# A change to a kernel

A Trainium2 kernel in raw Bass. Each change is traced through the code before it is run; then its result is given, and at the end why.

## The inputs

From the reference program:

~~~python
kernel_name = 'mk_seq_postln_d1_jaxref_r4_981e43'
~~~

The reference program's inputs, by name, type and shape:

~~~text
L0_attn_x: float32 [32, 512, 256]
L0_attn_W_attn: float32 [256, 512]
L0_attn_b_attn: float32 [512]
L0_attn_W_k2: float32 [256, 256]
L0_attn_b_k2: float32 [256]
L0_attn_W_proj: float32 [256, 256]
L0_attn_b_proj: float32 [256]
L0_ffn_router_indices: int32 [512, 2]
L0_ffn_routing_weights: float32 [512, 8]
L0_ffn_gate_up_proj: float32 [8, 256, 512]
L0_ffn_gate_up_proj_bias: float32 [8, 512]
L0_ffn_down_proj: float32 [8, 256, 256]
L0_ffn_down_proj_bias: float32 [8, 256]
~~~

## The kernel

This version passes the check below. Parts that the changes do not touch are left out, as marked.

~~~python
from contextlib import ExitStack
import numpy as np
import concourse.bass as bass
from concourse import mybir
F32 = mybir.dt.float32
F32R = mybir.dt.float32r
BF16 = mybir.dt.bfloat16
I32 = mybir.dt.int32
ALU = mybir.AluOpType
ACT = mybir.ActivationFunctionType
P = 128
HEADS, HEAD_DIM = 16, 16
GROUP = 4
GROUPS = HEADS // GROUP
UNITS = 2 * GROUPS
SLOTS = 10
LEAD = 5
HIGH, LOW = 0, 1
PARTS_Q = (HIGH, HIGH, LOW)
PARTS_K = (HIGH, LOW, HIGH)
TERMS = len(PARTS_Q)
SCORE_ROWS = TERMS * HEAD_DIM
MAX_PARTS = 2
SIDES, SIDE = 2, 64
MASKED = -1e30
LN_EPS = 1e-5
HUGE = 3e38
SWIGLU_ALPHA, LIMIT = 1.702, 7.0
KEY_BANKS = [[(h, 0, 0)] for h in range(4)] + [[(h, 3, 0), (h, 1, 128)] for h in range(4)] + [
    [(0, 2, 0), (2, 2, 256)], [(1, 2, 0), (3, 2, 256)]]
BANK_OF = {(h, kb): (n, col) for n, parts in enumerate(KEY_BANKS) for h, kb, col in parts}
MAX_BANKS = [[(h, 3, 0)] for h in (1, 0, 3, 2)] + [[(h, 2, 0), (h, 0, 384)] for h in (1, 0, 3, 2)] + [
    [(1, 1, 0), (3, 1, 256)], [(0, 1, 0), (2, 1, 256)]]
MAX_BEFORE = [sum(len(b) for b in MAX_BANKS[:n]) for n in range(SLOTS + 1)]
TRIANGLES = [(512, 2, 1), (512, 2, 1), (512, 2, 2), (512, 2, 2), (256, 4, 1)]
PIECES = {(7, 4): ("k", 0, 0), (0, 4): ("q", 0, 1), (1, 4): ("k", 1, 2), (2, 4): ("q", 1, 3),
          (4, 4): ("k2", 0, 4), (5, 4): ("k2", 1, 5)}
N_PIECES = len(PIECES)
RING, KEY_DEPTH, MAX_DEPTH, JUNK = 6, 3, 3, 2
RUNS = {0: (0, 1, 2), 3: (3, 4), 5: (5, 6, 7), 8: (8, 9)}
FFN_SLOTS = (3, 4, 5, 7, 8, 9)
USUAL = {"proj": ((3, 4), (6, 4)), "added": ((3, 5), (6, 5)), "stats": ((4, 5), (5, 5), (7, 5), (8, 1)),
         "var": ((8, 3),), "guess": ((8, 4),), "refine": ((8, 5),), "apply": ((8, 8), (11, 5), (12, 4), (13, 2)), "store": ((13, 4),)}
LAST = {"proj": ((3, 4), (4, 4)), "added": ((3, 6), (4, 6)), "stats": ((3, 8), (3, 9), (4, 8), (4, 9)),
        "var": ((5, 0),), "guess": ((5, 1),), "refine": ((5, 2),), "apply": ((5, 3), (5, 4), (5, 5), (5, 6)), "store": ((5, 7),)}
def piece_ending(place, slot, ahead, batches):
    if (place, slot) not in PIECES:
        return None
    kind, hf, turn = PIECES[place, slot]
    b = ahead + (2 if place == UNITS - 1 else 1)
    return (kind, hf, b, N_PIECES * b + turn) if 0 <= b < batches else None
def build_layer(nc, x, x_turned, w_attn, b_qk, w_k2, w_proj, b_proj,
                router_indices, routing_weights, w_up, b_up, w_down, b_down, out):
    batches, tokens, width = x.shape
    blocks = tokens // P
    halves = width // P
    pairs = HEADS // SIDES
    pairs_half = pairs // halves
    experts, _, inter2 = w_up.shape
    inter = inter2 // 2
    routed = router_indices.shape[0]
    assert (tokens, width) == (512, 256) and routed == tokens and inter == width and batches > 1
    end = UNITS * batches
    n_rows = experts * inter2 // P
    last = blocks - 1
    ctx = ExitStack()
    with ctx:
        def sb(name, shape, dt=F32):
            return ctx.enter_context(nc.sbuf_tensor(name, shape, dt))
        def ps(name, cols):
            return ctx.enter_context(nc.psum_tensor(name, [P, cols], F32))
        def sem(name):
            return ctx.enter_context(nc.semaphore(name))
        ident = sb("ident", [P, P])
        wq = [sb(f"wq_{part}", [P, halves, 2 * halves, P], F32R) for part in "hl"]
        wk2 = [sb(f"wk2_{part}", [P, halves, halves, P], F32R) for part in "hl"]
        wp = sb("wp", [P, halves, width])
        bias_qk = sb("bias_qk", [P, 3 * halves])
        bias2 = sb("bias2", [P, width])
        stacks_at = nc.sbuf_base
        stack_q = [sb(f"stack_q{i}", [P, pairs, tokens], F32R) for i in range(2)]
        stack_k = [sb(f"stack_k{i}", [P, pairs, tokens], F32R) for i in range(2)]
        stack_k2 = [sb(f"stack_k2{i}", [P, pairs, tokens], F32R) for i in range(2)]
        prob_at = nc.sbuf_base
        prob = [sb(f"prob{i}", [P, 1024]) for i in range(RING)]
        wq_full = nc.alloc_sbuf_tensor_at("wq_full", [P, halves, 2 * halves, P], F32, offset=prob_at)
        wk2_full = nc.alloc_sbuf_tensor_at("wk2_full", [P, halves, halves, P], F32, offset=prob_at + pairs * tokens)
        row_ones = [nc.alloc_sbuf_tensor_at(f"row_ones{a}", [P, 3], F32, offset=prob_at + 2 * pairs * tokens + 32 * a) for a in range(2)]
        value1 = sb("value1", [P, blocks, HEADS, HEAD_DIM + 1])
        value2 = sb("value2", [P, blocks, HEADS, HEAD_DIM + 1])
        x_in = [sb(f"x_in{i}", [P, blocks, width]) for i in range(3)]
        x_next = sb("x_next", [P, blocks, width])
        y_sum = [sb(f"y_sum{i}", [P, blocks, width]) for i in range(2)]
        y_second = [sb(f"y_second{i}", [P, blocks, GROUP, HEAD_DIM]) for i in range(2)]
        y_t = sb("y_t", [P, halves, tokens])
        x_full_at = nc.sbuf_base
        x_full = sb("x_full", [P, halves, tokens])
        x_t = [sb(f"x_t_{part}", [P, halves, tokens], F32R) for part in "hl"]
        heads_t = sb("heads_t", [P, tokens])
        part_f = [sb(f"part_f{i}", [P, tokens]) for i in range(2)]
        part_h = [sb(f"part_h{i}", [P, tokens], F32R) for i in range(2)]
        part_l = [sb(f"part_l{i}", [P, tokens], F32R) for i in range(2)]
        max_cols = [sb(f"max_cols{i}", [P, 2, SIDES, pairs, blocks]) for i in range(2)]
        neg_h = sb("neg_h", [64, P], F32R)
        neg_l = sb("neg_l", [64, P], F32R)
        mask_rows = [sb(f"mask_rows{i}", [P, tokens], BF16) for i in range(2)]
        mask_first = sb("mask_first", [P, P], BF16)
        junk = [sb(f"junk{i}", [P, tokens], BF16) for i in range(JUNK)]
        sum_floor = sb("sum_floor", [P, 1])
        rden = sb("rden", [P, blocks, GROUP])
        stats = sb("stats", [P, blocks, 6])
        mean_var = sb("mean_var", [P, blocks, 2])
        var_eps = sb("var_eps", [P, blocks])
        log_var = sb("log_var", [P, blocks])
        rstd = sb("rstd", [P, 5, blocks])
        shift = sb("shift", [P, blocks])
        x1_routed = nc.alloc_sbuf_tensor_at("x1_routed", [P, blocks, width], F32, offset=x_full_at)
        score_t = [ps(f"score_t{i}", 512) for i in range(KEY_DEPTH)]
        score = [ps(f"score{i}", 512) for i in range(MAX_DEPTH)]
        out_t = ps("out_t", 512)
# ... lines 121 to 126 left out
        s_filled = [sem(f"s_filled{i}") for i in range(4)]
        s_key, s_qry, s_pv, s_turned, s_piece, s_yt_pe, s_proj, s_neg_pe = (
            sem(f"s_{n}") for n in ("key", "qry", "pv", "turned", "piece", "yt_pe", "proj", "neg_pe"))
        s_exp, s_heads, s_full, s_yt, s_negh, s_rstd, s_apply = (
            sem(f"s_{n}") for n in ("exp", "heads", "full", "yt", "negh", "rstd", "apply"))
        s_max, s_negl, s_value1, s_floor, s_rden, s_normal, s_attended, s_stats, s_aggr = (
            sem(f"s_{n}") for n in ("max", "negl", "value1", "floor", "rden", "normal", "attended", "stats", "aggr"))
        s_mask, s_split, s_xsplit, s_value2, s_added, s_biased, s_ln = (
            sem(f"s_{n}") for n in ("mask", "split", "xsplit", "value2", "added", "biased", "ln"))
        s_fin, s_fbias = sem("s_fin"), sem("s_fbias")
        s_fup = [sem(f"s_fup{i}") for i in range(2)]
# ... lines 138 to 145 left out
        GATE, UP, DOWN = range(3)
        def over_stack(name, stack, first, shape, dt=F32):
            at = stacks_at + (2 * stack + spare) * pairs * tokens * 4 + 4 * first
            return nc.alloc_sbuf_tensor_at(name, [P, *shape], dt, offset=at)[:, :] if len(shape) == 1 else \
                nc.alloc_sbuf_tensor_at(name, [P, *shape], dt, offset=at)[:, :, :]
# ... lines 151 to 173 left out
        EXPERTS_FROM, PER_EXPERT = 10, 6
        n_steps = EXPERTS_FROM + PER_EXPERT * (experts + 1)
        step_times = [SLOTS * u + s for u in range(ffn_first, end) for s in FFN_SLOTS]
        step_times += [SLOTS * u + s for u in range(end, end + UNITS) for s in range(0, SLOTS, 2)]
        step_at = {t: i for i, t in enumerate(step_times[:n_steps])}
        tail = 0
        while SLOTS * end + tail <= max(max(step_at) + 4, SLOTS * (end + UNITS + 1)):
            tail += SLOTS
        def up_of(time):
            i = step_at.get(time, 0) - EXPERTS_FROM
            ex, k = divmod(i, PER_EXPERT)
            if i < 0 or ex >= experts or k not in (0, 1, 2, 4):
                return None
            k = (0, 1, 2, None, 3)[k]
            return ex, k // 2, k % 2
        def down_of(time):
            i = step_at.get(time, 0) - EXPERTS_FROM
            ex, k = divmod(i, PER_EXPERT)
            return (ex - 1, (k - 3) // 2) if i >= PER_EXPERT and k in (3, 5) else None
        times = range(SLOTS * (-UNITS - 2), SLOTS * end + tail)
        NORMS = batches + 1
        TWICE_SCALE, TWICE_EPS = 1.0 + LN_EPS, LN_EPS * LN_EPS
        def due(what, time):
            for b in range(max(0, time // SLOTS // UNITS - 2), min(batches, time // SLOTS // UNITS)):
                for n, (u, slot) in enumerate((LAST if b == batches - 1 else USUAL)[what]):
                    if time == SLOTS * (UNITS * (b + 1) + u) + slot:
                        return b, n
            return None
        def unit_parts(unit):
            return unit // UNITS, unit % UNITS // GROUPS, unit % GROUPS
        def refine(e, m):
            e.wait_ge(s_rstd, 2 * (m + 1))
            e.tensor_tensor(rstd[:, 1, :], rstd[:, 0, :], rstd[:, 0, :], ALU.mult).then_inc(s_ln, 1)
# ... lines 207 to 218 left out
        def guess_rstd(e, m):
            e.wait_ge(s_ln, 7 * m + 1)
            e.activation(log_var[:, :], var_eps[:, :], ACT.Ln).then_inc(s_rstd, 1)
            e.wait_ge(s_rstd, 2 * m + 1)
            e.activation(rstd[:, 0, :], log_var[:, :], ACT.Exp, scale=-0.5).then_inc(s_rstd, 1)
        def apply_norm(e, m, t, dst, src):
            if t == 0:
                e.wait_ge(s_ln, 7 * (m + 1))
            e.activation(dst[:, t, :], src[:, t, :], ACT.Identity, bias=shift[:, t:t + 1],
                         scale=rstd[:, 4, t:t + 1]).then_inc(s_apply, 1)
        def fill_stack(e, a, i):
            stack = (stack_k, stack_k2)[a][i]
            zeros = bass.AP(ident[:, :].tensor, ident[:, :].offset, [list(ident[:, :].ap[0]), [0, pairs], [0, tokens]])
            e.activation(stack[:, :, :], zeros, ACT.Identity, bias=row_ones[a][:, 2:3], scale=0.0).then_inc(s_filled[2 * a + i], 1)
        def stack_piece(e, kind, hf, b, n):
# ... lines 234 to 237 left out
            if b >= 2:
                reader = UNITS * (b - 2) + (0 if kind == "k" else GROUPS) + (hf + 1) * GROUPS // halves - 1
                e.wait_ge(s_key, SLOTS * (reader + 1))
            for part, tile in enumerate((part_h[n % 2], part_l[n % 2])):
# ... lines 242 to 248 left out
        def take_stats(e, m, t, src):
            if t == 0 and m:
                e.wait_ge(s_aggr, m)
            e.bn_stats(stats[:, t, :], src[:, t, :]).then_inc(s_stats, 1)
        def aggregate(e, m):
            e.wait_ge(s_stats, blocks * (m + 1))
            if m:
                e.wait_ge(s_ln, 7 * m)
            for t in range(blocks):
                done = e.bn_aggr(mean_var[:, t, :], stats[:, t, :])
            done.then_inc(s_aggr, 1)
        block = ctx.enter_context(nc.Block())
        @block.sync
        def _(e):
# ... lines 263 to 266 left out
            for time in times:
# ... lines 268 to 270 left out
                if (place, slot) == (7, 5) and 0 <= b < batches:
                    if b == 0:
                        e.wait_ge(s_const, 3)
                    else:
                        e.wait_ge(s_value2, GROUPS * b)
                    e.dma_start(x_next[:, 0:last, :], x[b, 1:1 + last * P, :].rearrange("(t p) c -> p t c", p=P)).then_inc(s_next, 16)
                    e.dma_start(x_next[0:P - 1, last, :], x[b, 1 + last * P:tokens, :]).then_inc(s_next, 16)
# ... lines 278 to 296 left out
                for a, b in ((0, ahead + 1), (1, ahead)):
                    if (place, slot) == ((7, 3), (3, 3))[a] and 0 <= b < batches:
# ... lines 299 to 301 left out
                        for part, tile in enumerate((neg_h, neg_l)):
                            for side in range(SIDES):
                                row = SIDE * side + SCORE_ROWS + MAX_PARTS * a + part
                                e.dma_start(stack_q[b % 2][row:row + 1, :, :].bitcast(F32),
                                            tile[32 * side:32 * (side + 1), :].bitcast(F32)).then_inc(s_maxrow[a], 16)
                now_due = due("store", time)
                if now_due:
                    b = now_due[0]
# ... lines 310 to 340 left out
                e.dma_start(out[0].rearrange("(t p) c -> p t c", p=P)[:, rows2, :], result[:, rows2, :]).then_inc(s_out, 16)
            e.wait_ge(s_out, 16 * (batches + 2))
        @block.gpsimd
        def _(e):
            e.memset(ident[:, :], 1.0).then_inc(s_const, 1)
            e.wait_ge(s_const, 1)
            e.affine_select(out=ident[:, :], in_=ident[:, :], compare_op=ALU.is_equal, fill=0.0,
                            base=0, pattern=[[1, P]], channel_multiplier=-1).then_inc(s_const, 1)
            e.memset(x_next[:, :, :], 0.0).then_inc(s_const, 1)
            e.memset(value1[:, :, :, :], 1.0).then_inc(s_const, 1)
            e.memset(value2[:, :, :, :], 1.0).then_inc(s_const, 1)
            for tile in (mask_rows[0], mask_rows[1], mask_first):
                e.memset(tile[:, :], 0.0).then_inc(s_const, 1)
            e.wait_ge(s_const, 8)
            for a in range(2):
                tri = mask_rows[a][:, tokens - P:tokens]
                e.affine_select(out=tri, in_=tri, compare_op=ALU.is_ge, fill=MASKED, base=-a, pattern=[[-1, P]],
                                channel_multiplier=1).then_inc(s_const, 1)
            e.affine_select(out=mask_first[:, :], in_=mask_first[:, :], compare_op=ALU.is_ge, fill=MASKED, base=-1,
                            pattern=[[-1, P]], channel_multiplier=1).then_inc(s_const, 1)
            for time in times:
                unit, slot = divmod(time, SLOTS)
                place, ahead = unit % UNITS, unit // UNITS
                if 0 <= unit < end and slot % 2:
                    pair = time // 2
                    step, runs, cut = TRIANGLES[slot // 2]
                    view = prob[pair % RING][:, :].rearrange("p (r s) -> p r s", s=step)[:, :, 0:cut * P]
                    e.wait_ge(s_exp, time + 1)
                    e.affine_select(out=view, in_=view, compare_op=ALU.is_ge, fill=0.0, base=-unit_parts(unit)[1],
                                    pattern=[[0, runs], [0, cut], [1, P]], channel_multiplier=-1).then_inc(s_mask, 1)
                for half in range(2):
                    if (place, slot) == ((4, 4), (7, 6))[half] and 0 <= ahead < batches:
                        rows2 = x_in[ahead % 3][:, 2 * half:2 * half + 2, :]
                        wide = bass.AP(bias2[:, :].tensor, bias2[:, :].offset, [list(bias2[:, :].ap[0]), [0, 2], [1, width]])
                        e.wait_ge(s_value1, ahead + 1)
                        if ahead == 0:
                            e.wait_ge(s_bias, 1)
                        e.tensor_tensor(rows2, rows2, wide, ALU.add).then_inc(s_biased, 1)
                for a, b in ((0, ahead + 1), (1, ahead)):
                    if (place, slot) == ((7, 2), (3, 2))[a] and 0 <= b < batches:
                        e.wait_ge(s_negh, 2 * b + a + 1)
                        e.tensor_tensor(neg_l[:, :], neg_l[:, :].bitcast(F32), neg_h[:, :].bitcast(F32), ALU.subtract).then_inc(s_negl, 1)
                ended = time - 6
                piece = piece_ending(ended // SLOTS % UNITS, ended % SLOTS, ended // SLOTS // UNITS, batches)
                if piece:
                    n, i = piece[3], piece[3] % 2
                    e.wait_ge(s_full, n + 1)
                    if n >= 2:
                        was, was_hf = [v[:2] for v in PIECES.values() if v[2] == (n - 2) % N_PIECES][0]
                        e.wait_ge(s_stack[was, was_hf], 16 * TERMS * SIDES * ((n - 2) // N_PIECES + 1))
                    e.tensor_copy(part_h[i][:, :], part_f[i][:, :]).then_inc(s_split, 1)
                    e.wait_ge(s_split, 2 * n + 1)
                    e.tensor_tensor(part_l[i][:, :], part_f[i][:, :], part_h[i][:, :].bitcast(F32), ALU.subtract).then_inc(s_split, 1)
                for c in range(halves):
                    b = ahead + 2
                    if (place, slot) == (6, (4, 7)[c]) and 0 <= b < batches:
                        if c == 0:
                            e.wait_ge(s_xt, 16 * (b + 1))
                            if b:
                                e.wait_ge(s_piece, N_PIECES * b)
                        e.tensor_copy(x_t[HIGH][:, c, :], x_full[:, c, :]).then_inc(s_xsplit, 1)
                        e.wait_ge(s_xsplit, 2 * (halves * b + c) + 1)
                        e.tensor_tensor(x_t[LOW][:, c, :], x_full[:, c, :], x_t[HIGH][:, c, :].bitcast(F32),
                                        ALU.subtract).then_inc(s_xsplit, 1)
                if (place, slot) == (7, 4) and 0 <= ahead + 1 < batches:
                    b = ahead + 1
                    if b == 0:
                        e.wait_ge(s_wproj, 32)
                        e.tensor_tensor(bias2[:, :], bias2[:, :], bias2[:, :], ALU.add).then_inc(s_bias, 1)
                    e.wait_ge(s_x, 16 * (b + 1))
                    if b:
                        e.wait_ge(s_pv, GROUP * (UNITS * (b - 1) + GROUPS))
                    e.tensor_copy(value1[:, :, :, 0:HEAD_DIM],
                                  x_in[b % 3][:, :, :].rearrange("p t (h d) -> p t h d", d=HEAD_DIM)).then_inc(s_value1, 1)
                done = unit - 2
                if slot == 2 and 0 <= done < end:
                    b, a, g = unit_parts(done)
                    chans = slice(g * GROUP * HEAD_DIM, (g + 1) * GROUP * HEAD_DIM)
                    y = y_sum[b % 2][:, :, chans].rearrange("p t (h d) -> p t h d", d=HEAD_DIM)
                    e.wait_ge(s_normal, done + 1)
                    if a:
                        if g == 0:
                            e.wait_ge(s_value2, GROUPS * (b + 1))
                        e.tensor_tensor(y, y, y_second[g % 2][:, :, :, :], ALU.add).then_inc(s_added, 1)
                    else:
                        nxt = x_next[:, :, chans].rearrange("p t (h d) -> p t h d", d=HEAD_DIM)
                        if g == 0:
                            e.wait_ge(s_next, 32 * (b + 1))
                        if b >= 1:
                            e.wait_ge(s_pv, GROUP * (UNITS * (b - 1) + GROUPS + g + 1))
                        e.tensor_tensor(value2[:, :, GROUP * g:GROUP * g + GROUP, 0:HEAD_DIM], nxt, y,
                                        ALU.subtract).then_inc(s_value2, 1)
                now_due = due("var", time)
                if now_due:
                    b = now_due[0]
                    e.wait_ge(s_aggr, b + 1)
                    e.tensor_scalar(var_eps[:, :], mean_var[:, :, 1], TWICE_SCALE if b else 1.0, TWICE_EPS if b else LN_EPS,
                                    ALU.mult, ALU.add).then_inc(s_ln, 1)
                now_due = due("refine", time)
                if now_due:
                    refine(e, now_due[0])
                made = up_of(time - 2)
                if made and made[2] == 1:
                    n = halves * made[0] + made[1]
                    e.wait_ge(s_finv, 2 * (n + 1))
                    e.tensor_tensor(sigm[n % 2], gate[n % 2], sigm[n % 2], ALU.mult).then_inc(s_fglu, 1)
            e.wait_ge(s_aggr, NORMS)
            e.tensor_scalar(var_eps[:, :], mean_var[:, :, 1], LN_EPS, None, ALU.add).then_inc(s_ln, 1)
            refine(e, NORMS - 1)
        @block.scalar
        def _(e):
            e.preload_act_table_set("natural_log_exp_and_others")
            e.wait_ge(s_ones, 4)
            fill_stack(e, 0, 0)
            fill_stack(e, 1, 0)
            for time in times:
                unit, slot = divmod(time, SLOTS)
                place, ahead = unit % UNITS, unit // UNITS
                if 0 <= unit < end:
                    pair = time // 2
                    if slot % 2 == 0 and pair >= RING:
                        u, k = divmod(pair - RING, SLOTS // 2)
                        e.wait_ge(s_pv, GROUP * u + (1, 1, 3, 3, 4)[k])
                    e.wait_ge(s_key, time + 1)
                    e.activation(prob[pair % RING][:, slot % 2 * 512:slot % 2 * 512 + 512], score_t[time % KEY_DEPTH][:, :], ACT.Exp,
                                 scale=1.0 / np.sqrt(HEAD_DIM).item()).then_inc(s_exp, 1)
                piece = piece_ending(place, slot, ahead, batches)
                if piece:
                    kind, hf, b, n = piece
                    column = {"q": hf, "k": halves + hf, "k2": 2 * halves + hf}[kind]
                    e.wait_ge(s_piece, n + 1)
                    if n == 0:
                        e.wait_ge(s_wq, 32)
                    if n >= 2:
                        e.wait_ge(s_split, 2 * (n - 1))
                    e.activation(part_f[n % 2][:, :], misc[:, :], ACT.Identity, bias=bias_qk[:, column:column + 1]).then_inc(s_full, 1)
                ended = time - 9
                piece = piece_ending(ended // SLOTS % UNITS, ended % SLOTS, ended // SLOTS // UNITS, batches)
                if piece and piece[0] == "q" and piece[2] == 0:
                    stack_piece(e, *piece)
                    fill_stack(e, piece[1], 1)
                for a, b in ((0, ahead + 1), (1, ahead)):
                    if (place, slot) == ((7, 2), (3, 2))[a] and 0 <= b < batches:
                        m = 2 * b + a
                        e.wait_ge(s_neg_pe, m + 1)
                        if m:
                            e.wait_ge(s_maxrow[1 - a], 16 * MAX_PARTS * SIDES * (b + a))
                        e.activation(neg_h[:, :], misc[0:64, 0:P], ACT.Copy, scale=-1.0)
                        e.activation(neg_l[:, :].bitcast(F32), misc[0:64, 0:P], ACT.Copy, scale=-1.0).then_inc(s_negh, 1)
                if slot == 2 and 0 <= unit - 1 < end:
                    e.wait_ge(s_pv, GROUP * unit)
                    if unit == 1:
                        e.wait_ge(s_floor, GROUP)
                    if unit >= 2:
                        e.wait_ge(s_turned, unit - 1)
                    e.activation(heads_t[:, :], out_t[:, :], ACT.Identity, bias=sum_floor[:, 0:1]).then_inc(s_heads, 1)
                for hf in range(halves):
# ... lines 498 to 503 left out
                b = ahead - 1
                now_due = due("guess", time)
                if now_due:
                    guess_rstd(e, now_due[0])
                now_due = due("apply", time)
                if now_due:
                    b, t = now_due
# ... lines 511 to 546 left out
        def _(e):
            e.wait_ge(s_const, 11)
            e.wait_ge(s_empty, 1)
            def weigh(unit, kb, first, count, start=False, stop=False):
                b, a, g = unit_parts(unit)
                value = value2 if a else value1
                for h in range(GROUP):
                    n, col = BANK_OF[h, kb]
                    pair = (SLOTS * unit + n) // 2
                    at = n % 2 * 512 + col + first - P * kb
                    if h == 0 or BANK_OF[h, kb][0] // 2 != BANK_OF[h - 1, kb][0] // 2:
                        e.wait_ge(s_mask, pair + 1)
                    done = e.matmul(out_t[32 * h:32 * h + HEAD_DIM + 1, first:first + count], value[:, kb, GROUP * g + h, :],
                                    prob[pair % RING][:, at:at + count], start=start, stop=stop, skip_group_check=True)
                done.then_inc(s_pv, 1)
            for time in times:
                unit, slot = divmod(time, SLOTS)
                place, ahead = unit % UNITS, unit // UNITS
                for at in RUNS.get(slot, ()):
                    now = SLOTS * unit + at
                    here, later = 0 <= unit < end, 0 <= unit + LEAD < end
                    if here:
                        b, a, g = unit_parts(unit)
                        if at == 0 and g == 0:
                            if b < 2:
# ... lines 572 to 575 left out
                    if later:
                        b, a, g = unit_parts(unit + LEAD)
                        number = now + SLOTS * LEAD
                        if at == 0 and g % (GROUPS // halves) == 0:
                            hf = g * halves // GROUPS
                            e.wait_ge(s_stack["q", hf], 16 * TERMS * SIDES * (b + 1))
                            e.wait_ge(s_stack["k2" if a else "k", hf], 16 * TERMS * SIDES * (b + 1))
# ... lines 583 to 585 left out
                    for i in range(2):
                        if here and i < len(KEY_BANKS[at]):
                            b, a, g = unit_parts(unit)
                            h, kb, col = KEY_BANKS[at][i]
                            pair, side = divmod(GROUP * g + h, SIDES)
# ... lines 591 to 597 left out
                        if later and i < len(MAX_BANKS[at]):
                            b, a, g = unit_parts(unit + LEAD)
                            h, qb, col = MAX_BANKS[at][i]
                            pair, side = divmod(GROUP * g + h, SIDES)
# ... lines 602 to 606 left out
                            if i == len(MAX_BANKS[at]) - 1:
                                done.then_inc(s_qry, 1)
                if slot == 2 and 0 <= unit - 1 < end:
                    weigh(unit - 1, 1, P, 3 * P)
                    weigh(unit - 1, 3, 3 * P, P)
                    weigh(unit - 1, 2, 2 * P, 2 * P, stop=True)
                for a, b in ((0, ahead + 1), (1, ahead)):
                    if (place, slot) == ((7, 2), (3, 2))[a] and 0 <= b < batches:
                        e.wait_ge(s_max, MAX_BEFORE[SLOTS] * (UNITS * b + GROUPS * (a + 1)))
                        if unit < 2:
                            e.wait_ge(s_full, min(N_PIECES * (b + 1) + (4 if a else 0), N_PIECES * batches))
                        if unit >= 2:
                            e.wait_ge(s_normal, unit - 1)
                        e.transpose(misc[0:64, 0:P], max_cols[b % 2][:, a, :, :, :].rearrange("p s h q -> p (s h q)"),
                                    ident[:, :]).then_inc(s_neg_pe, 1)
                piece = piece_ending(place, slot, ahead, batches)
                if piece:
# ... lines 624 to 630 left out
                    if unit >= 2:
                        e.wait_ge(s_normal, unit - 1)
                    if place == UNITS - 1 and ahead + 1 >= 0:
                        e.wait_ge(s_negh, 2 * ahead + 3)
# ... lines 635 to 643 left out
                if 0 <= b < batches:
                    for hf in range(halves):
                        if (place, slot) == ((1, 4), (2, 4))[hf]:
                            e.wait_ge(s_heads, min(unit, end))
                            e.wait_ge(s_added, GROUPS * b + GROUPS // halves * (hf + 1))
                            if hf:
                                e.wait_ge(s_yt, halves * b + 1)
                            for t in range(blocks):
                                done = e.transpose(out_t[:, t * P:(t + 1) * P], y_sum[b % 2][:, t, hf * P:(hf + 1) * P], ident[:, :])
                            done.then_inc(s_yt_pe, 1)
                now_due = due("proj", time)
                if now_due:
                    b, pair = now_due
                    if b == 0 and pair == 0:
                        e.wait_ge(s_wproj, 32)
                    e.wait_ge(s_yt, halves * (b + 1))
                    e.wait_ge(s_heads, min(unit, end))
                    if pair:
                        e.wait_ge(s_attended, 2 * b + 1)
# ... lines 663 to 667 left out
                    done.then_inc(s_proj, 1)
                if slot == 7 and 0 <= unit - 1 < end:
                    e.wait_ge(s_heads, unit)
                    made = piece_ending(place, 4, ahead, batches)
# ... lines 672 to 675 left out
                    elif unit >= 2:
                        e.wait_ge(s_normal, unit - 1)
                    for t in range(blocks):
                        done = e.transpose(misc[:, t * P:(t + 1) * P], heads_t[:, t * P:(t + 1) * P], ident[:, :])
                    done.then_inc(s_turned, 1)
                if slot == 9 and 0 <= unit < end:
                    b, a, g = unit_parts(unit)
                    if a:
                        e.wait_ge(s_value2, GROUPS * b + g + 1)
                    elif g == 0:
                        e.wait_ge(s_value1, b + 1)
# ... lines 687 to 694 left out
                for hf, at in ((0, X1_0), (1, X1_1)):
                    if i == at:
                        if hf == 0:
                            e.wait_ge(s_x1, 16)
                            e.wait_ge(s_max, MAX_BEFORE[SLOTS] * end)
                        for t in range(blocks):
                            done = e.transpose(banks[hf][:, t * P:(t + 1) * P], x1_routed[:, t, hf * P:(hf + 1) * P], ident[:, :])
# ... lines 702 to 722 left out
                        done.then_inc(s_fturn, 1)
                made = up_of(time)
                if made:
                    ex, fb, two = made
                    n = halves * ex + fb
                    if (fb, two) == (0, 0):
                        e.wait_ge(s_fup[ex % 2], 16 * (ex // 2 + 1))
                    if n == 0:
                        if two:
                            e.wait_ge(s_fadd, 1)
                    else:
                        e.wait_ge(s_flift if two else s_fgate, 2 * n if two else n)
                    for c in range(halves):
                        done = e.matmul(banks[two], up_w[ex % 2][:, c, 2 * P * fb + two:2 * P * (fb + 1):2], x1_t[:, c, :],
                                        start=(c == 0), stop=(c == halves - 1))
                    done.then_inc(s_fgu, 1)
                made = down_of(time)
                if made:
                    ex, pair = made
                    if pair == 0:
                        e.wait_ge(s_finner, halves * (ex + 1))
                        e.wait_ge(s_fdown[ex % 2], 16 * (ex // 2 + 1))
                        if ex == 0:
                            e.wait_ge(s_fadd, 2)
                    if (ex, pair) != (0, 0):
                        e.wait_ge(s_facc, 2 * (2 * ex + pair))
                    for j in range(2):
                        t = 2 * pair + j
                        for c in range(halves):
                            done = e.matmul(banks[DOWN][:, j * width:(j + 1) * width], inner[ex % 2][:, c, t * P:(t + 1) * P],
                                            down_w[ex % 2][:, c, :], start=(c == 0), stop=(c == halves - 1))
                    done.then_inc(s_fdn, 1)
        @block.vector
        def _(e):
            e.wait_ge(s_const, 2)
            for a in range(2):
                first = SCORE_ROWS + MAX_PARTS * a
                e.tensor_tensor(row_ones[a][:, 0:2], ident[:, first:first + 2], ident[:, SIDE + first:SIDE + first + 2],
                                ALU.add).then_inc(s_ones, 1)
                e.wait_ge(s_ones, 2 * a + 1)
                e.tensor_tensor(row_ones[a][:, 2:3], row_ones[a][:, 0:1], row_ones[a][:, 1:2], ALU.add).then_inc(s_ones, 1)
            e.memset(out_t[:, :], 0.0).then_inc(s_empty, 1)
            for i, (parts, full) in enumerate(((wq, wq_full), (wk2, wk2_full))):
                if i == 0:
                    e.wait_ge(s_wq, 32)
                else:
                    e.wait_ge(s_wk2, 16)
                    e.wait_ge(s_piece, 1)
                e.tensor_copy(parts[HIGH][:, :, :, :], full[:, :, :, :]).then_inc(s_wsplit, 1)
                e.wait_ge(s_wsplit, 2 * i + 1)
                e.tensor_tensor(parts[LOW][:, :, :, :], full[:, :, :, :], parts[HIGH][:, :, :, :].bitcast(F32),
                                ALU.subtract).then_inc(s_wsplit, 1)
            e.wait_ge(s_const, 11)
            e.memset(mask_first[0:1, 0:1], 0.0)
            e.tensor_scalar(sum_floor[:, :], ident[:, HEAD_DIM:HEAD_DIM + 1], 1e-30, None, ALU.mult).then_inc(s_floor, 1)
            for h in range(1, GROUP):
                e.wait_ge(s_floor, h)
                e.scalar_tensor_tensor(out=sum_floor[:, :], in0=ident[:, 32 * h + HEAD_DIM:32 * h + HEAD_DIM + 1], scalar=1e-30,
                                       in1=sum_floor[:, :], op0=ALU.mult, op1=ALU.add).then_inc(s_floor, 1)
            for time in times:
                unit, slot = divmod(time, SLOTS)
                place, ahead = unit % UNITS, unit // UNITS
                if 0 <= unit + LEAD < end:
                    b, a, g = unit_parts(unit + LEAD)
                    number = time + SLOTS * LEAD
                    for i, (h, qb, col) in enumerate(MAX_BANKS[slot]):
                        head, n = GROUP * g + h, P * (qb + 1)
                        mask = mask_first[:, :] if a and qb == 0 else mask_rows[a][:, tokens - n:tokens]
                        count = MAX_BEFORE[SLOTS] * (unit + LEAD) + MAX_BEFORE[slot] + i
                        if i == 0:
                            e.wait_ge(s_qry, number + 1)
                        if count >= JUNK:
                            e.wait_ge(s_max, count - JUNK + 1)
                        e.tensor_tensor_reduce(junk[count % JUNK][:, 0:n], score[number % MAX_DEPTH][:, col:col + n], mask, 1.0, -3e38,
                                               ALU.add, ALU.max, max_cols[b % 2][:, a, head % SIDES, head // SIDES, qb:qb + 1]).then_inc(s_max, 1)
                if slot == 7 and 0 <= unit - 1 < end:
                    b, a, g = unit_parts(unit - 1)
                    heads = misc[:, :].rearrange("p (t h w) -> p t h w", t=blocks, h=GROUP)
                    sums = heads[:, :, :, HEAD_DIM]
                    chans = slice(g * GROUP * HEAD_DIM, (g + 1) * GROUP * HEAD_DIM)
                    y = y_sum[b % 2][:, :, chans].rearrange("p t (h d) -> p t h d", d=HEAD_DIM)
                    wide = bass.AP(rden[:, :, :].tensor, rden[:, :, :].offset,
                                   [list(rden[:, :, :].ap[0]), [GROUP, blocks], [1, GROUP], [0, HEAD_DIM]])
                    e.wait_ge(s_turned, unit)
                    if unit - 1:
                        e.wait_ge(s_normal, unit - 1)
                    e.reciprocal(rden[:, :, :], sums).then_inc(s_rden, 1)
                    e.wait_ge(s_rden, unit)
                    if a and unit - 1 >= GROUPS + 2:
                        e.wait_ge(s_added, GROUPS * b + g - 1)
                    elif not a and g == 0 and b >= 2:
                        e.wait_ge(s_yt_pe, halves * (b - 1))
                    e.tensor_tensor(y_second[g % 2][:, :, :, :] if a else y, heads[:, :, :, 0:HEAD_DIM], wide, ALU.mult).then_inc(s_normal, 1)
                now_due = due("added", time)
                if now_due:
                    b, pair = now_due
                    rows2 = x_in[b % 3][:, 2 * pair:2 * pair + 2, :]
                    e.wait_ge(s_proj, 2 * b + pair + 1)
                    e.wait_ge(s_biased, 2 * b + pair + 1)
                    e.tensor_tensor(rows2, out_t[:, :].rearrange("p (t c) -> p t c", t=2), rows2, ALU.add).then_inc(s_attended, 1)
                now_due = due("stats", time)
                if now_due:
                    b, t = now_due
                    if t % 2 == 0:
                        e.wait_ge(s_attended, 2 * b + t // 2 + 1)
                    take_stats(e, b, t, x_in[b % 3])
                    if t == last:
                        aggregate(e, b)
                if step_at.get(time - 2) == LOADS:
                    e.wait_ge(s_fin, 64)
                    e.tensor_copy(chosen, chosen_i).then_inc(s_coef, 1)
                    for ex in range(experts):
                        e.wait_ge(s_coef, 2 * ex + 1)
                        e.tensor_scalar(same, chosen, float(ex), None, ALU.is_equal).then_inc(s_coef, 1)
                        e.wait_ge(s_coef, 2 * ex + 2)
                        e.tensor_tensor(coef[:, :, ex], same[:, :, 0], same[:, :, 1], ALU.add).then_inc(s_coef, 1)
                    e.wait_ge(s_coef, 2 * experts + 1)
                    e.tensor_tensor(coef, coef, route, ALU.mult).then_inc(s_coef, 1)
                for pair in range(2):
                    if step_at.get(time) == DOWN_BIAS + pair:
                        k, rows2 = (UP, DOWN)[pair], slice(2 * pair, 2 * pair + 2)
                        e.wait_ge(s_fturn, 5 + pair)
                        e.tensor_tensor(ffn[:, rows2, :], banks[k].rearrange("p (t c) -> p t c", t=2),
                                        x1_routed[:, rows2, :], ALU.add).then_inc(s_fadd, 1)
                made = up_of(time)
                if made:
                    ex, fb, two = made
                    n = halves * ex + fb
                    bias = up_b[:, (two * experts + ex) * halves + fb:(two * experts + ex) * halves + fb + 1]
                    if n == 0 and two == 0:
                        e.wait_ge(s_fbias, 16)
                    e.wait_ge(s_fgu, 2 * n + two + 1)
                    if n >= 2 and two == 0:
                        e.wait_ge(s_finner, n - 1)
                    if two == 0:
                        e.tensor_scalar(gate[n % 2], banks[GATE], bias, LIMIT, ALU.add, ALU.min).then_inc(s_fgate, 1)
                    else:
                        e.tensor_scalar(lift[n % 2], banks[UP], bias, LIMIT, ALU.add, ALU.min).then_inc(s_flift, 1)
                        e.wait_ge(s_flift, 2 * n + 1)
                        e.tensor_scalar(lift[n % 2], lift[n % 2], -LIMIT, 1.0, ALU.max, ALU.add).then_inc(s_flift, 1)
                made = down_of(time)
                if made:
                    ex, pair = made
                    e.wait_ge(s_fdn, 2 * ex + pair + 1)
                    if ex == 0:
                        e.wait_ge(s_fadd, pair + 1)
                    else:
                        e.wait_ge(s_facc, 2 * (2 * (ex - 1) + pair + 1))
                    for j in range(2):
                        t = 2 * pair + j
                        e.scalar_tensor_tensor(out=ffn[:, t, :], in0=banks[DOWN][:, j * width:(j + 1) * width], scalar=coef[:, t, ex:ex + 1],
                                               in1=ffn[:, t, :], op0=ALU.mult, op1=ALU.add).then_inc(s_facc, 1)
                    if ex == experts - 1:
                        for t in (2 * pair, 2 * pair + 1):
                            e.wait_ge(s_facc, 4 * ex + t + 1)
                            take_stats(e, NORMS - 1, t, ffn)
                made = up_of(time - 1)
                if made and made[2] == 1:
                    n = halves * made[0] + made[1]
                    e.wait_ge(s_fexp, n + 1)
                    e.tensor_scalar(sigm[n % 2], sigm[n % 2], HUGE, 1.0, ALU.min, ALU.add).then_inc(s_fsig, 1)
                made = up_of(time - 3)
                if made and made[2] == 1:
                    ex, fb, _two = made
# ... lines 887 to 892 left out
NAMES = ["L0_attn_x", "x_turned", "L0_attn_W_attn", "b_qk", "L0_attn_W_k2", "L0_attn_W_proj",
         "L0_attn_b_proj", "L0_ffn_router_indices", "L0_ffn_routing_weights", "L0_ffn_gate_up_proj",
         "L0_ffn_gate_up_proj_bias", "L0_ffn_down_proj", "L0_ffn_down_proj_bias"]
def by_side(a):
    lead, n = a.shape[:-1], a.shape[-1] // (HEADS * HEAD_DIM)
    a = a.reshape(*lead, n, 2, HEADS // 4, SIDES, HEAD_DIM)
    return np.moveaxis(a, -3, -1).reshape(*lead, -1)
def kernel(**inputs):
# ... lines 901 to 910 left out
    for name in NAMES:
        a = np.ascontiguousarray(laid[name])
        arrays[name] = a
        args.append(nc.dram_tensor(name, a.shape, mybir.dt.from_np(a.dtype), kind="ExternalInput").ap())
    shape = arrays["L0_attn_x"].shape
    args.append(nc.dram_tensor("layer_out", shape, F32, kind="ExternalOutput").ap())
# ... lines 917 to 920 left out
~~~

## The check

Each version is built for the chip and then run in the instruction-level simulator with its race detector on. The run must end, and the outputs must be finite and agree with the reference within bounds. A version can fail by a data race, a semaphore race, a deadlock, NaN or inf, wrong values, a read of memory that it has not written, or a refusal by the build. The simulator fills memory that was never written with NaN and refuses most reads of bytes that still belong to an earlier tile.

## Change 1, to the kernel above

~~~diff
--- before.py
+++ after.py
@@ -39,10 +39,10 @@
 RING, KEY_DEPTH, MAX_DEPTH, JUNK = 6, 3, 3, 2
 RUNS = {0: (0, 1, 2), 3: (3, 4), 5: (5, 6, 7), 8: (8, 9)}
 FFN_SLOTS = (3, 4, 5, 7, 8, 9)
-USUAL = {"proj": ((3, 4), (6, 4)), "added": ((3, 5), (6, 5)), "stats": ((4, 5), (5, 5), (7, 5), (8, 1)),
-         "var": ((8, 3),), "guess": ((8, 4),), "refine": ((8, 5),), "apply": ((8, 8), (11, 5), (12, 4), (13, 2)), "store": ((13, 4),)}
+USUAL = {"proj": ((3, 4), (6, 4)), "added": ((3, 4), (6, 4)), "stats": ((4, 4), (5, 4), (7, 4), (8, 4)),
+         "var": ((8, 5),), "guess": ((8, 6),), "refine": ((8, 7),), "apply": ((11, 3), (11, 4), (12, 3), (13, 3)), "store": ((13, 5),)}
 LAST = {"proj": ((3, 4), (4, 4)), "added": ((3, 6), (4, 6)), "stats": ((3, 8), (3, 9), (4, 8), (4, 9)),
-        "var": ((5, 0),), "guess": ((5, 1),), "refine": ((5, 2),), "apply": ((5, 3), (5, 4), (5, 5), (5, 6)), "store": ((5, 7),)}
+        "var": ((5, 4),), "guess": ((5, 5),), "refine": ((5, 6),), "apply": ((5, 7), (5, 8), (5, 9), (6, 0)), "store": ((6, 1),)}
 def piece_ending(place, slot, ahead, batches):
     if (place, slot) not in PIECES:
         return None
@@ -413,7 +413,7 @@
                     e.tensor_copy(value1[:, :, :, 0:HEAD_DIM],
                                   x_in[b % 3][:, :, :].rearrange("p t (h d) -> p t h d", d=HEAD_DIM)).then_inc(s_value1, 1)
                 done = unit - 2
-                if slot == 2 and 0 <= done < end:
+                if slot == 4 and 0 <= done < end:
                     b, a, g = unit_parts(done)
                     chans = slice(g * GROUP * HEAD_DIM, (g + 1) * GROUP * HEAD_DIM)
                     y = y_sum[b % 2][:, :, chans].rearrange("p t (h d) -> p t h d", d=HEAD_DIM)
@@ -795,20 +795,21 @@
                             e.wait_ge(s_max, count - JUNK + 1)
                         e.tensor_tensor_reduce(junk[count % JUNK][:, 0:n], score[number % MAX_DEPTH][:, col:col + n], mask, 1.0, -3e38,
                                                ALU.add, ALU.max, max_cols[b % 2][:, a, head % SIDES, head // SIDES, qb:qb + 1]).then_inc(s_max, 1)
-                if slot == 7 and 0 <= unit - 1 < end:
-                    b, a, g = unit_parts(unit - 1)
+                done = unit - 2
+                if slot == 1 and 0 <= done < end:
+                    b, a, g = unit_parts(done)
                     heads = misc[:, :].rearrange("p (t h w) -> p t h w", t=blocks, h=GROUP)
                     sums = heads[:, :, :, HEAD_DIM]
                     chans = slice(g * GROUP * HEAD_DIM, (g + 1) * GROUP * HEAD_DIM)
                     y = y_sum[b % 2][:, :, chans].rearrange("p t (h d) -> p t h d", d=HEAD_DIM)
                     wide = bass.AP(rden[:, :, :].tensor, rden[:, :, :].offset,
                                    [list(rden[:, :, :].ap[0]), [GROUP, blocks], [1, GROUP], [0, HEAD_DIM]])
-                    e.wait_ge(s_turned, unit)
-                    if unit - 1:
-                        e.wait_ge(s_normal, unit - 1)
+                    e.wait_ge(s_turned, done + 1)
+                    if done:
+                        e.wait_ge(s_normal, done)
                     e.reciprocal(rden[:, :, :], sums).then_inc(s_rden, 1)
-                    e.wait_ge(s_rden, unit)
-                    if a and unit - 1 >= GROUPS + 2:
+                    e.wait_ge(s_rden, done + 1)
+                    if a and done >= GROUPS + 2:
                         e.wait_ge(s_added, GROUPS * b + g - 1)
                     elif not a and g == 0 and b >= 2:
                         e.wait_ge(s_yt_pe, halves * (b - 1))
~~~

### Trace

1. Hunks in order.
   - `USUAL`: "added" moves to (3,4),(6,4); "stats" to (4,4),(5,4),(7,4),(8,4); "var", "guess", "refine" to (8,5),(8,6),(8,7); "apply" to (11,3),(11,4),(12,3),(13,3); "store" to (13,5). Touches `out_t`, `x_in`, `stats`, `mean_var`, `var_eps`, `rstd`, `shift`.
   - `LAST`: "var" to (5,4), "guess" (5,5), "refine" (5,6), "apply" (5,7),(5,8),(5,9),(6,0), "store" (6,1).
   - GpSimd: the `s_added`/`s_value2` block runs at slot 4 instead of 2, still for `done = unit - 2`.
   - Vector: the `reciprocal`/`s_normal` block runs at slot 1 for `done = unit - 2` instead of slot 7 for `unit - 1`. Touches `misc`, `rden`, `y_sum`, `y_second`. Counts are rewritten with `done`.

2. Do the rewritten counts match? Old, for unit-1 = d: `s_turned` d+1, `s_normal` d, `s_rden` d+1. New: the same numbers with done = d. First trip: unit 2, done 0, `s_turned >= 1`, no normal wait. Middle: unit 14, done 12, waits 13, 12, 13. Last: unit end+1, done end-1, waits end, end-1, end. `times` reaches past unit end+8 through `tail`, so every done is visited. The increments stay one per unit.

3. Could the later `s_normal` starve TensorE? At slot 2 of unit u the neg transpose waits `s_normal >= u - 1`. Vector gives u-1 at unit u slot 1 (done u-2). That Vector step waits `s_turned >= u - 1`, given by TensorE at unit u-1 slot 7. Before it, the max reduce at slot 1 waits `s_qry`, given by the run of `RUNS[0]` at slot 0. All lie earlier than slot 2. The piece at slot 4 and the heads transpose at slot 7 also want u-1. At u=2 the need is 1, given at unit 2 slot 1; at u=end the need is end-1, given at unit end slot 1. No cycle arises there.

4. `misc` now holds the turned heads from slot 7 to slot 1 of the next unit. Who could overwrite it in between? TensorE writes `misc` at slot 2 (neg), slot 4 (piece) and slot 7. The first two wait `s_normal >= unit - 1` for unit >= 2. Slot 7 waits it directly or takes the branch after `made = piece_ending(place, 4, ...)`; lines 672 to 675 are left out there. If a piece was made in this unit, its own wait at slot 4 already covered Vector's read, and TensorE matmuls start and complete in program order. For a place 3 unit the neg transpose at slot 2 carried the same wait. Unit 1 slot 4 writes before unit 0 is turned at slot 7, so the missing wait for unit < 2 is harmless. Unit 2 slot 4 waits 1, and unit 0's normalisation meets it.

5. Is Scalar's read of `misc` disturbed? At (7,2) and (3,2) it waits `s_neg_pe`; for pieces it waits `s_piece`. Vector's read at slot 1 is finished before TensorE writes for either, through `s_normal`. As the Trainium skill's PSUM page warns, even two readers in one bank and quadrant collide on ScalarE and VectorE. For Vector at unit u slot 1 against Scalar at unit u-1 slot 4: Vector waits `s_turned >= u - 1`, and the transpose behind it followed the piece's `s_full` or an earlier `s_normal`; the exact line is unprinted. The printed dependence of Vector on `s_turned` is unchanged by the edit.

6. GpSimd at unit u slot 4 waits `s_normal >= u - 1`, given at slot 1: earlier. Consumers of `s_value2`: TensorE slot 9 of unit 8b+4 needs 4b+1, given at unit 8b+2 slot 4; unit 8b+7 needs 4b+4, given at unit 8b+5 slot 4. `x_next` reloading at (7,5) needs 4b for the previous batch, also given by place 5 slot 4. Each is supplied beforehand.

7. Consumers of `s_added`: the transposes of `y_sum` at (1,4) need 4b+2, supplied for done 8b+5 at unit 8b+7 slot 4. At (2,4) the need is 4b+4; done 8b+7 comes at unit 8b+9, place 1 slot 4, ten slots before. For the last batch that is unit end+1, inside `times`, with Vector's step at end+1 slot 1.

8. `y_second[g % 2]` has two buffers. Done 6 (b=0, g=2) waits `s_added >= 1`: group 0 has been read. Done 12 (b=1, g=0) waits 3: group 2 of batch 0 has been read. Dones 4 and 5 have no earlier reader. Done d runs at unit d+2 slot 1, and the add it waits for is at unit d slot 4 or earlier, so the wait is reachable. `y_sum` at b=2, done 16 waits `s_yt_pe >= 2`, given in unit 10 for batch 0.

9. "proj" and "added" now share (3,4) and (6,4). Vector waits `s_proj >= 2b + pair + 1`. TensorE at (3,4) waits `s_yt` and `s_heads >= unit`, both from Scalar's earlier work; pair 1 waits `s_attended >= 2b + 1` from (3,4). Vector's max reduce at slot 4 needs `s_qry` from TensorE's slot 3 run. There is no dependence of the projection on Vector's same-slot work. The read of `out_t` is moved earlier, not later, in front of the weigh at slot 9; lines 687 to 694 are left out.

10. Statistics: (4,4) and (5,4) follow added pair 0; (7,4) and (8,4) follow pair 1; (4,4) and (7,4) wait `s_attended`. Aggregation at (8,4) waits `s_ln >= 7b`, from refine of b-1 eight units before. GpSimd var (8,5), Scalar guess (8,6), GpSimd refine (8,7), Scalar apply (11,3) ascend strictly. `apply_norm` waits `s_ln >= 7 * (m + 1)` only for t=0; later t follow in Scalar's order.

11. Do USUAL and LAST overlap for neighbouring batches? With B batches, batch B-2's (13,3) falls in unit 8B+5 slot 3. The last batch has var at slot 4, refine at 6, apply at 7. Thus the last old apply is issued before the new guess. Overwriting `rstd` row 4 and `shift` before that apply ends is guarded in refine, if at all; refine is partly left out and its waits are not edited. Stats of the last batch at (3,8) come after B-2's (8,4), unit 8B. Its aggregation wait 7(B-1) is met by refine in unit 8B slot 7.

12. Does `due` find u=13? time // 80 = b+2, and the range starts at b. (5,7) and (6,1) of the last batch have quotient b+1, inside the range. No two events of one kind share a time: store is unit 8B+5 slot 5 against 8B+6 slot 1, and apply is slot 3 against 7.

13. Store moves one slot later for usual batches. The sync queue's `x_in` loads and `s_out` waits are left out, so a load sitting between old and new store time cannot be excluded; no printed line shows one. The final FFN statistics wait `s_aggr` for the last batch, whose stats times are unchanged, and `s_ln` comes from GpSimd at unit end+5 slot 6.

14. Weighing: no printed wait turns circular and every count keeps its meaning. The riskiest new access is the longer life of `misc` until unit+1 slot 1, closed by `e.wait_ge(s_normal, unit - 1)` in front of the next TensorE write. The remaining doubt lies in the unprinted sync queue and refine lines. The forecast is a pass.

Verdict before the run: it passes the check (chance of passing: 85 in 100).

### Result

The version passed the check. It also gave the right result on a Trainium2 chip.

## Why change 1 passed

A near version failed with a data race:

~~~text
RaceCondition: Single-core race (core 0)
WRITE(rstd) without proper synchronization with prior op READ(rstd) which is Activation instruction #3456, but this WRITE is only synchronized with Activation instructions through #3455.
Prior Instruction I-16481 : ACT Activation out=[dt.float32@x_in1_set+256:[[1024, 128], [1, 256]]] in=[dt.float32@x_in1_set+256:[[1024, 128], [1, 256]], dt.float32@shift_set+1:[[4, 128], [1, 1]], dt.float32@rstd_set+17:[[20, 128], [1, 1]], 0] func=ActivationFunctionType.Identity  update:S[s_apply]++1
[cut]
~~~

From that version to this one:

~~~diff
--- before.py
+++ after.py
@@ -43,5 +43,5 @@
          "var": ((8, 5),), "guess": ((8, 6),), "refine": ((8, 7),), "apply": ((11, 3), (11, 4), (12, 3), (13, 3)), "store": ((13, 5),)}
 LAST = {"proj": ((3, 4), (4, 4)), "added": ((3, 6), (4, 6)), "stats": ((3, 8), (3, 9), (4, 8), (4, 9)),
-        "var": ((5, 0),), "guess": ((5, 1),), "refine": ((5, 2),), "apply": ((5, 3), (5, 4), (5, 5), (5, 6)), "store": ((5, 7),)}
+        "var": ((5, 4),), "guess": ((5, 5),), "refine": ((5, 6),), "apply": ((5, 7), (5, 8), (5, 9), (6, 0)), "store": ((6, 1),)}
 def piece_ending(place, slot, ahead, batches):
     if (place, slot) not in PIECES:
~~~

The easiest place to break is the batch boundary in `due`, which returns only the first match. With B batches, USUAL's last apply of batch B-2, `(13,3)`, falls in unit 8B+5 slot 3. The near version's LAST apply t=0, `(5,3)`, falls on that same time, so `due` returned batch B-2 and the last batch's t=0 was never emitted. Its wait went with it, because `e.wait_ge(s_ln, 7 * (m + 1))` stands under `if t == 0:`. The next apply, t=1 at `(5,4)`, then read `rstd` with no wait for GpSimd's refine.

The message fits. The read is on `x_in1` +256, `shift` +1 and `rstd` +17 = 4*4+1, so it is t=1. The write is ordered only through Activation #3455, likely batch B-2's t=3, and not through #3456. The writer is likely refine of the last batch; its lines are partly left out and the message does not print the writer.

Here LAST apply begins at `(5,7)`, so no time is shared. The t=0 wait is emitted, refine is at `(5,6)`, and the four applies read after it. The deciding rule comes from the code: one event per kind and time, with the wait carried by t=0 alone.

The trace in hindsight. Step 12 decided it: "No two events of one kind share a time", with "apply is slot 3 against 7". It did not say that a shared time would drop t=0 together with its `s_ln` wait. Step 14 named the longer life of `misc` as the riskiest access, whereas the near version's fault was at the LAST table. Step 10 did note that only t=0 waits.

Steps 4, 5, 9, 11 and 13 met left-out lines: the branch before the heads transpose, the lines before the weigh, parts of refine, and the sync queue. The pass settles these for this program in the simulator, and the chip run gave the right result. Neither shows which unseen wait guards the `rstd` overwrite.

To carry over. When table entries that place work in time are moved, and the lookup returns only the first match, check at the boundary between the usual and the last batch that no two entries of one kind share a time. A swallowed first item also takes the wait that covers the items after it.
